# A change to a kernel

A Trainium2 kernel in raw Bass. Each change is traced through the code before it is run; then its result is given, and at the end why.

## The inputs

From the reference program:

~~~python
kernel_name = 'mk_conv_preact_d1_conv_nchw64_r2_933e22'
~~~

The reference program's inputs, by name, type and shape:

~~~text
x: float32 [4, 32, 128, 128]
L0_conv_qw: float32 [32, 32, 3, 3]
L0_conv_qb: float32 [32]
L0_conv_kw: float32 [32, 32, 3, 3]
L0_conv_kb: float32 [32]
L0_conv_vw: float32 [32, 32, 3, 3]
L0_conv_vb: float32 [32]
L0_conv_gq: float32 [128]
L0_conv_bq: float32 [128]
L0_conv_gk: float32 [128]
L0_conv_bk: float32 [128]
L0_conv_gv: float32 [128]
L0_conv_bv: float32 [128]
L0_conv_bias_table: float32 [225, 8]
L0_conv_proj_w: float32 [128, 128]
L0_conv_proj_b: float32 [128]
L0_conv_c1w: float32 [32, 32, 3, 3]
L0_conv_c1b: float32 [32]
L0_conv_c2w: float32 [32, 32, 3, 3]
L0_conv_c2b: float32 [32]
~~~

## The kernel

This version passes the check below. Parts that the changes do not touch are left out, as marked.

~~~python
from contextlib import ExitStack
import numpy as np
import concourse.bass as bass
from concourse import mybir
F32 = mybir.dt.float32
F16 = mybir.dt.float16
BF16 = mybir.dt.bfloat16
ALU = mybir.AluOpType
ACT = mybir.ActivationFunctionType
AX = mybir.AxisListType
P = 128
B, C, IMG = 4, 32, 128
WIN = 16
TS = WIN // 2
TOK = TS * TS
E = 4 * C
HEADS = 8
HD = E // HEADS
HP = HEADS // 2
NROW = IMG // WIN
NWIN = IMG // WIN
PAIRS = NROW * NWIN // 2
G = IMG // 2
NT = G * G
HROWS = WIN + 2
HALF = TS + 1
NPAIR = NWIN // 2
QKV = 3 * E
VW = 2 * HD + 1
GN_EPS = 1e-5
LN_EPS = 1e-5
SCALE = (C // HEADS) ** -0.5
XN_UP = 64.0
W_TOP = 16.0
F16_TOP = 60000.0
LN_BOUND = float(E) ** 0.5
GN_BOUND = float(IMG)
GQ, BQ, GK, BK, GV, BV, PB, C1B, EVEN, ODD, C2B, EVEN2, ODD2, WIN0, WIN1, GVP, GVP1, BVP, BVP1 = range(19)
NVEC = 19
# ... lines 40 to 43 left out
def conv_attention(nc, x_al, x_sh, wqkv, bqkv, bias_t, proj_t, vecs, w1, w2, ident, sel_mean, sel_ones, out):
    with ExitStack() as ctx:
        def sb(name, shape, dt=F32):
            return ctx.enter_context(nc.sbuf_tensor(name, shape, dt))
        def psum(name, shape, dt=F32):
            return ctx.enter_context(nc.psum_tensor(name, shape, dt))
        def sem(name):
            return ctx.enter_context(nc.semaphore(name))
        y_ps = [psum(f"y_ps{i}", [P, 512]) for i in range(2)]
        t_ps = psum("t_ps", [P, 2, 2, P])
        s_ps = psum("s_ps", [P, 2, 512])
# ... lines 55 to 71 left out
        projg = sb("projg", [P, 2, P])
# ... lines 73 to 106 left out
        xr = sb("xr", [P, G, G])
# ... lines 108 to 112 left out
        xf = [sb(f"xf{i}", [P, 512]) for i in range(T2N)]
        xs = [sb(f"xs{i}", [P, NPAIR, 2, HALF * 2 * TS]) for i in range(2)]
        xnf = [sb(f"xnf{i}", [P, NPAIR, 2, HALF * 2 * TS]) for i in range(2)]
        x_hi = [sb(f"x_hi{i}", [P, NPAIR, 2, HALF * 2 * TS], F16) for i in range(2)]
        x_lo = [sb(f"x_lo{i}", [P, NPAIR, 2, HALF * 2 * TS], F16) for i in range(2)]
        ot = [sb(f"ot{i}", [P, 512]) for i in range(2)]
        ln_st = [sb(f"ln_st{i}", [P, 3, 6]) for i in range(2)]
        ln_mv = [sb(f"ln_mv{i}", [P, 3, 2]) for i in range(2)]
# ... lines 121 to 163 left out
        image_scaled = sem("image_scaled")
        xr_begun = sem("xr_begun")
        xn_scales = sem("xn_scales")
        xn_raw = sem("xn_raw")
# ... lines 168 to 178 left out
        tr_done = sem("tr_done")
        qkt_done = sem("qkt_done")
        scores_done = sem("scores_done")
        biased = sem("biased")
        maxed = sem("maxed")
        shifted = sem("shifted")
        exped = sem("exped")
        ptr_done = sem("ptr_done")
        pt_copied = sem("pt_copied")
        pv_done = sem("pv_done")
        sums_inv = sem("sums_inv")
        normed = sem("normed")
        ot_done = sem("ot_done")
        ot_copied = sem("ot_copied")
        proj_done = sem("proj_done")
        xr_added = sem("xr_added")
        c1_done = sem("c1_done")
        gelu_done = sem("gelu_done")
# ... lines 197 to 205 left out
        HEAD = range(-5, 4)
        c_ps = [y_ps[0][:, :], y_ps[1][:, :], s_ps[:, 0, :], s_ps[:, 1, :]]
        def head(b, step, last=None):
            for i in HEAD:
                step(i, b * PAIRS, b * (PAIRS // 2), b * NROW, b * (NROW // 2), 0, b, last=last)
        def steps(e, b, step, followed):
            for i in range(HEAD.stop, PAIRS + 5):
                step(i, b * PAIRS, b * (PAIRS // 2), b * NROW, b * (NROW // 2), 0, b, followed)
        def rows_of(t, z):
            return t[:, :, z, 2 * TS * (1 - z):2 * TS * (TS + 1 - z)]
        def by_head(y):
            return y.rearrange("p (y h x) -> p h y x", y=2, h=HEADS)
        c1_in = {28: (0,), 29: (1,), 30: (2,), 31: (3,), 32: (4, 5), 33: (6, 7), 34: (8,), 35: (9,), 36: (10,)}
        t_bank = t_ps[:, :, :, :].rearrange("p t m n -> p (t m n)")
        c1_bank = [t_bank if t == 10 else c_ps[t % 2 if t < 4 else (t + 2) % 4] for t in range(T1N)]
        pt_bank = pt_ps[:, :, :].rearrange("p h n -> p (h n)")
        c2_bank = [c_ps[3], c_ps[2], pt_bank, o_bank[:, :], ox_ps[:, :], pt_bank, o_bank[:, :], ox_ps[:, :]]
        proj_bank = [[s_ps[:, w, 256:512] for w in range(2)] for r in range(6)]
        proj_bank += [[ox_ps[:, 0:256], t_bank[:, 0:256]], [ox_ps[:, 0:256], pt_bank[:, 0:256]]]
        c2_in = {-5: (0,), -4: (1,), -3: (2,), -2: (3,), -1: (4,), 0: (5,), 1: (6,), 2: (7,)}
        result_in = {-4: (0,), -3: (1,), -2: (2,), -1: (3,), 0: (4,), 1: (5,), 2: (6,), 3: (7,)}
# ... lines 227 to 233 left out
        def images(image):
            for b in range(B):
                image(b, b < B - 1)
        def has(n):
            return 0 <= n < PAIRS
        block = ctx.enter_context(nc.Block())
        @block.sync
        def _(sp):
            def load(dst, src, done):
                sp.dma_start(dst[tuple(slice(None) for _ in dst.shape)], src).then_inc(done, 16)
            for dst, src in ((wst, wqkv), (vec, vecs), (idf, ident), (bst, bqkv), (ones_f, sel_ones),
                             (selm, sel_mean)):
                load(dst, src, loaded_qkv)
            def load_image(b):
                for k in range(4):
                    cols = slice(NT // 4 * k, NT // 4 * (k + 1))
                    sp.dma_start(xst[:, cols], x_al[b, :, cols]).then_inc(loaded_xst[k], 16)
            def row(b, r):
                if r >= 2:
                    sp.wait_ge(xn_done, b * NROW + r)
                else:
                    sp.wait_ge(xn_done, b * NROW + 1)
                sp.dma_start(xs[r % 2][:, :, :, :], x_sh[b, :, r, :].rearrange("p (m z t) -> p m z t", m=NPAIR, z=2)).then_inc(
                    loaded_xs[r % 2], 16)
            def image(b, followed):
# ... lines 259 to 263 left out
                if followed:
                    sp.wait_ge(xr_begun, b * 4 + 5)
                    load_image(b + 1)
                    for r in range(4):
# ... lines 268 to 281 left out
        def _(v):
            n = [0]
            def link(ins):
                n[0] += 1
                ins.then_inc(setup_dve, 1)
                v.wait_ge(setup_dve, n[0])
            v.memset(neg_half[:, :], -0.5).then_inc(xr_begun, 1)
            v.memset(wait_slot[:, :], 0.0).then_inc(xn_done, 1)
            v.memset(q_aff[:, :, :], 0.0)
            v.memset(xn_aff[:, :], 0.0).then_inc(xr_added, ADD0)
            v.memset(pbias[:, :], 0.0).then_inc(y_ready, 1)
            v.memset(up[:, :], 0.0).then_inc(stored, 16)
# ... lines 294 to 297 left out
            def spread(n, lo, hi):
                v.wait_ge(spread_pe, 2 * n + 1)
                v.tensor_reduce(top[0:hi - lo, :], t_ps[0:hi - lo, 0, 0, :], AX.X, ALU.max).then_inc(topped, 1)
                v.wait_ge(topped, n + 1)
                v.tensor_scalar(top_diag[0:hi - lo, 0:hi - lo], idf[0:hi - lo, 0:hi - lo], top[0:hi - lo, 0:1], None,
                                ALU.mult).then_inc(amax_done, 1)
                v.wait_ge(spread_pe, 2 * n + 2)
                link(v.tensor_copy(amax_all[:, lo:hi], t_ps[:, 0, 0, 0:hi - lo]))
# ... lines 306 to 318 left out
            for t in range(3):
                cols = slice(E * t, E * (t + 1))
                v.tensor_scalar(bst[:, cols], bst[:, cols], cw[:, t:t + 1], None, ALU.mult).then_inc(bias_scaled, 1)
            link(v.tensor_tensor(eps_y[:, :], cw[:, :], cw[:, :], ALU.mult))
            def low_weights():
                for t in range(3):
                    cols = slice(E * t, E * (t + 1))
                    v.wait_ge(w_hi_done, t + 1)
                    v.scalar_tensor_tensor(w_lo[:, :, cols], wst[:, :, cols], sw[:, t:t + 1], w_hi[:, :, cols],
                                           ALU.mult, ALU.subtract).then_inc(weights_ready, 1)
            def qk_scales():
                for par in range(2):
                    v.tensor_scalar(q_aff[:, par, :], vec[:, GQ:BQ + 1], vec[:, EVEN + par:EVEN + par + 1], SCALE,
                                    ALU.mult, ALU.mult)
                    v.tensor_scalar(k_aff[:, par, :], vec[:, GK:BK + 1], vec[:, EVEN2 + par:EVEN2 + par + 1], None,
                                    ALU.mult)
                link(v.tensor_scalar(eps_y[:, :], eps_y[:, :], LN_EPS, None, ALU.mult))
            def largest():
                v.wait_ge(loaded_consts, 16 * 4)
                v.tensor_reduce(amax[:, A_PROJ:A_PROJ + 1], projw[:, :, :], AX.XY, ALU.max, apply_absolute_value=True)
                v.tensor_reduce(amax[:, A_C1:A_C1 + 1], w1s[:, :, :], AX.XY, ALU.max, apply_absolute_value=True)
                v.tensor_reduce(amax[:, A_C2:A_C2 + 1], w2s[:, :, :], AX.XY, ALU.max, apply_absolute_value=True).then_inc(
                    amax_done, 1)
            def conv_scales():
                spread(1, A_PROJ, A_C2 + 1)
                a_vec = lambda k: amax_all[:, A_VEC + k:A_VEC + k + 1]
                v.tensor_scalar(wtop[:, :], amax_all[:, A_C1:A_C2 + 1], 1e-15, None, ALU.max)
                link(v.scalar_tensor_tensor(vb[:, 0:1], a_vec(GV), LN_BOUND, a_vec(BV), ALU.mult, ALU.add))
                v.reciprocal(w_up[:, :], wtop[:, :])
                link(v.scalar_tensor_tensor(vb[:, 1:2], amax_all[:, A_PROJ:A_PROJ + 1], float(E), vb[:, 0:1],
                                            ALU.mult, ALU.mult))
                v.tensor_scalar(w_up[:, :], w_up[:, :], W_TOP, None, ALU.mult)
                link(v.scalar_tensor_tensor(bound[:, 0:1], vb[:, 1:2], GN_BOUND, a_vec(PB), ALU.add, ALU.add))
                link(v.tensor_scalar(bound[:, 1:2], bound[:, 0:1], wtop[:, 0:1], 9.0 * C, ALU.mult, ALU.mult))
                link(v.tensor_scalar(bound[:, 1:2], bound[:, 1:2], a_vec(C1B), 1e-10, ALU.add, ALU.max))
                link(v.reciprocal(up[:, :], bound[:, :]))
                link(v.tensor_scalar(up[:, :], up[:, :], F16_TOP, None, ALU.mult))
                v.tensor_scalar(x_down[:, :], bound[:, 0:1], 1.0 / F16_TOP, None, ALU.mult)
                link(v.tensor_tensor(y_up[:, :], up[:, :], w_up[:, :], ALU.mult))
                link(v.reciprocal(y_down[:, :], y_up[:, :]))
                for par in range(2):
                    v.tensor_scalar(projg[:, par, :], projw[:, par, :], vec[:, GVP + par:GVP + par + 1], up[:, 0:1],
                                    ALU.mult, ALU.mult)
                v.wait_ge(setup_pe, 1)
                v.tensor_scalar(pbias[:, :], pt_ps[:, 0, 0:1], vec[:, PB:PB + 1], up[:, 0:1], ALU.add, ALU.mult).then_inc(
                    c_scales, 1)
                v.wait_ge(c_scales, 1)
            def low_conv_weights():
                for j, (w, hi, lo) in enumerate(((w1s, w1_hi, w1_lo), (w2s, w2_hi, w2_lo))):
                    v.wait_ge(c_hi_done, j + 1)
                    v.scalar_tensor_tensor(lo[:, :, :], w[:, :, :], w_up[:, j:j + 1], hi[:, :, :], ALU.mult,
                                           ALU.subtract).then_inc(c_scaled, 1)
            def stats(b, j):
                if j % 2 == 0:
                    v.wait_ge(loaded_xst[j // 2], 16 * b + 16)
                ins = v.bn_stats(gst[:, j, :], xst[:, 512 * j:512 * (j + 1)])
                if j == 7:
                    ins.then_inc(gn_chain, 1)
            def moments(b):
                v.wait_ge(gn_chain, b * 7 + 1)
                v.tensor_copy(wait_slot[:, :], vec[:, 0:1])
                v.bn_aggr(gmv[:, :], gst[:, :, :]).then_inc(gn_dve, 1)
            def mean_scale(b):
                v.wait_ge(gn_pe, b * 2 + 1)
                v.tensor_copy(gm[:, 0:1], t_ps[:, 0, 0, 0:1]).then_inc(gn_chain, 1)
                v.wait_ge(gn_chain, b * 7 + 2)
                v.tensor_tensor(gm[:, 1:2], gmv[:, 0:1], gm[:, 0:1], ALU.subtract).then_inc(gn_chain, 1)
                v.wait_ge(gn_chain, b * 7 + 3)
                v.scalar_tensor_tensor(gm[:, 2:3], gm[:, 1:2], gm[:, 1:2], gmv[:, 1:2], ALU.mult, ALU.add).then_inc(
                    gn_dve, 1)
            def variance(b):
                v.wait_ge(gn_pe, b * 2 + 2)
                v.tensor_scalar(gm[:, 3:4], t_ps[:, 0, 0, 0:1], GN_EPS, None, ALU.add).then_inc(gn_dve, 1)
            def row_scales(b):
                v.wait_ge(gn_pool, b + 1)
                v.tensor_scalar(xn_aff[:, 0:1], gm[:, 4:5], XN_UP, None, ALU.mult).then_inc(gn_chain, 1)
                v.wait_ge(gn_chain, b * 7 + 4)
                v.scalar_tensor_tensor(xn_aff[:, 1:2], gm[:, 0:1], -1.0, xn_aff[:, 0:1], ALU.mult, ALU.mult).then_inc(
                    xn_scales, 1)
            def start_scales(b):
                v.tensor_tensor(gm[:, 7:8], gm[:, 4:5], up[:, 0:1], ALU.mult).then_inc(gn_chain, 1)
                v.wait_ge(gn_chain, b * 7 + 5)
                v.tensor_tensor(gm[:, 5:6], gm[:, 0:1], gm[:, 7:8], ALU.mult).then_inc(gn_chain, 1)
                v.wait_ge(gn_chain, b * 7 + 6)
                v.tensor_tensor(gm[:, 6:7], pbias[:, :], gm[:, 5:6], ALU.subtract).then_inc(gn_chain, 1)
                v.wait_ge(gn_chain, b * 7 + 7)
            def row(r, r0):
                v.wait_ge(xn_raw, r0 + (r + 1))
                t = xnf[r % 2][:, :, :, :].rearrange("p m z (n t) -> p (m z n) t", t=2 * TS)
                v.memset(t[0:C, :, 0:2], 0.0)
                v.memset(t[3 * C:4 * C, :, 2 * TS - 2:2 * TS], 0.0).then_inc(xn_done, 1)
            def low(b, t):
                rows = slice(T1R * t, T1R * (t + 1))
                v.wait_ge(gelu_done, b * T1N + (t + 1))
                v.tensor_scalar(h_hi[:, rows, :], hst[t % 6][:, :, :], up[:, 1:2], None, ALU.mult).then_inc(
                    h_hi_done, 1)
                v.wait_ge(h_hi_done, b * T1N + (t + 1))
                v.scalar_tensor_tensor(h_lo[:, rows, :], hst[t % 6][:, :, :], up[:, 1:2], h_hi[:, rows, :],
                                       ALU.mult, ALU.subtract).then_inc(h_split, 1)
            def border(b, done, zeros):
                v.wait_ge(h_split, b * T1N + done)
                for h in (h_hi, h_lo):
                    if done == T1N:
                        rows, edge = slice(T1R * BORDER1, G + 1), h[0:64, G:G + 1, :]
                    else:
                        rows, edge = slice(0, T1R * BORDER1), h[64:128, 0:1, :]
                    ins = v.memset(edge, 0.0)
                ins.then_inc(h_rows, 1)
                v.wait_ge(h_rows, b * 2 + zeros)
                for h in (h_hi, h_lo):
                    for q in range(4):
                        out_of = 0 if q % 2 else G
                        ins = v.memset(h[32 * q:32 * q + 32, rows, out_of:out_of + 1], 0.0)
                ins.then_inc(h_border, 1)
            def step(i, p0, h0, r0, rr0, row0, b=None, followed=False, last=None):
                if followed and i == PAIRS - 2:
                    mean_scale(b + 1)
                if followed and i == PAIRS - 1:
                    variance(b + 1)
                if followed and i == PAIRS + 1:
                    for r in range(2):
                        row(r, (b + 1) * NROW)
                if has(i + 5):
                    m = i + 5
                    v.wait_ge(conv_done, p0 + (m + 1))
                    if m >= 2:
                        v.wait_ge(ln_scales, p0 + (m - 1))
                    for t in range(3):
                        ins = v.bn_stats(ln_st[m % 2][:, t, :], y_ps[m % 2][:, E * t:E * (t + 1)])
                    ins.then_inc(ln_stats, 1)
                    v.wait_ge(ln_stats, p0 + (m + 1))
                    v.tensor_copy(wait_slot[:, :], vec[:, 0:1])
                    for t in range(3):
                        ins = v.bn_aggr(ln_mv[m % 2][:, t, :], ln_st[m % 2][:, t, :])
                    ins.then_inc(ln_moments, 1)
                if last is not None and i == HEAD.start:
                    for t in range(BORDER1, T1N):
                        low(last, t)
                    border(last, T1N, 2)
                if last is not None:
                    for t in result_in.get(i, ()):
                        sum_input(last, t)
                        result(last, t)
                if has(i):
                    v.wait_ge(scores_done, p0 + (i + 1))
                    if i >= 4:
                        v.wait_ge(ptr_done, p0 + (i - 3))
                    v.tensor_tensor(sc[i % 4][:, :, :, :].rearrange("p (a h) k w -> p a (h k w)", a=2),
                                    s_ps[:, :, 0:256], biasS[:, :, :], ALU.add).then_inc(biased, 1)
                if has(i):
                    v.wait_ge(biased, p0 + (i + 1))
                    if i >= 2:
                        v.wait_ge(shifted, p0 + (i - 1))
                    v.tensor_reduce(mx[i % 2][:, :, :], sc[i % 4][:, :, :, :].rearrange("p h k w -> p h w k"), AX.X,
                                    ALU.max).then_inc(maxed, 1)
                if has(i - 2):
                    m = i - 2
                    v.wait_ge(ptr_done, p0 + (m + 1))
                    if m >= 2:
                        v.wait_ge(pv_done, p0 + (m - 1))
                    v.tensor_copy(pt[m % 2][:, :, :], pt_ps[:, :, :]).then_inc(pt_copied, 1)
                if i % 4 == 1 and 2 <= (i + 11) // 4 < NROW:
                    row((i + 11) // 4, r0)
                if has(i - 3):
                    m = i - 3
                    v.wait_ge(pv_done, p0 + (m + 1))
                    v.reciprocal(rs[m % 2][:, :, :], o_ps[:, :, :, VW - 1]).then_inc(sums_inv, 1)
                    v.wait_ge(sums_inv, p0 + (m + 1))
                    if m >= 4:
                        v.wait_ge(ot_done, p0 + (m - 3))
                    for par in range(2):
                        q = slice(64 * par, 64 * par + 64)
                        ins = v.tensor_tensor(
                            on[m % 4][q, :, :, :],
                            o_ps[q, :, :, HD * par:HD * (par + 1)].rearrange("p h w d -> p w h d"),
                            rs[m % 2][q, :, :].rearrange("p h w -> p w h").unsqueeze(3).to_broadcast(
                                [64, 2, HP, HD]),
                            ALU.mult)
                    ins.then_inc(normed, 1)
                if i % 4 == 0 and i >= 8:
                    r = (i - 8) // 4
                    v.wait_ge(proj_done, r0 + (r + 1))
                    if i == 8:
                        v.wait_ge(xr_begun, b * 4 + 5)
                    rows = xr[:, TS * r:TS * (r + 1), :].rearrange("p i (m w j) -> p w (i m) j", w=2, j=TS)
                    if r < 6:
                        v.tensor_tensor(rows, rows, s_ps[:, :, 256:512].rearrange("p w (n j) -> p w n j", j=TS),
                                        ALU.add).then_inc(xr_added, 1)
                    else:
                        for w in range(2):
                            ins = v.tensor_tensor(rows[:, w, :, :], rows[:, w, :, :],
                                                  proj_bank[r][w].rearrange("p (n j) -> p n j", j=TS), ALU.add)
                        ins.then_inc(xr_added, 1)
                if followed:
                    for j in stats_in.get(i, ()):
                        stats(b + 1, j)
                    if i == PAIRS - 4:
                        moments(b + 1)
                for t in low_in.get(i, ()):
                    low(b, t)
                if followed and i == PAIRS - 1:
                    row_scales(b + 1)
                    start_scales(b + 1)
            def sum_input(b, t):
                v.wait_ge(xf_biased, b * T2N + (t + 1))
                v.scalar_tensor_tensor(xf[t][:, :], xr[:, T2R * t:T2R * (t + 1), :].rearrange("p i j -> p (i j)"),
                                       x_down[:, 0:1], xf[t][:, :], ALU.mult, ALU.add).then_inc(xr_summed, 1)
            def result(b, t):
                v.wait_ge(c2_done, b * T2N + (t + 1))
                v.wait_ge(xr_summed, b * T2N + (t + 1))
                v.scalar_tensor_tensor(xf[t][:, :], c2_bank[t], y_down[:, 1:2], xf[t][:, :], ALU.mult,
                                       ALU.add).then_inc(y_ready, 1)
            def image(b, followed):
                steps(v, b, step, followed)
                low(b, 9)
                border(b, BORDER1, 1)
                if followed:
                    head(b + 1, step, b)
                else:
                    for t in range(BORDER1, T1N):
                        low(b, t)
                    border(b, T1N, 2)
                    for t in range(T2N):
                        sum_input(b, t)
                        result(b, t)
            qk_scales()
            low_weights()
            for j in range(8):
                stats(0, j)
            moments(0)
            mean_scale(0)
            variance(0)
            row_scales(0)
            row(0, 0)
            row(1, 0)
            largest()
            conv_scales()
            start_scales(0)
# ... lines 557 to 560 left out
        def _(pool):
            for t in v_bd:
                pool.memset(t[:, :, :, :], 0.0)
            for t in x_hi + x_lo:
                pool.memset(t[:, :, 0, 0:2 * TS], 0.0)
                pool.memset(t[:, :, 1, 2 * TS * TS:2 * TS * HALF], 0.0)
            for t in (xr_hi, xr_lo):
                for k in (0, G + 1):
# ... lines 569 to 579 left out
            def bias_link(ins):
                n[0] += 1
                ins.then_inc(bias_split, 1)
                pool.wait_ge(bias_split, n[0])
# ... lines 584 to 587 left out
            def inverse(b):
                pool.wait_ge(gn_dve, b * 3 + 3)
                pool.tensor_tensor(gm[:, 4:5], gm[:, 3:4], neg_half[:, 0:1], ALU.pow).then_inc(gn_pool, 1)
            def low(r, z, p0, r0, first=False):
                pool.wait_ge(xhi_done, (r0 + r) * 2 + z + 1)
                if r >= 2 or not first:
                    pool.wait_ge(conv_done, p0 + (4 * r - 4))
                pool.tensor_tensor(rows_of(x_lo[r % 2], z), rows_of(xnf[r % 2], z), rows_of(x_hi[r % 2], z),
                                   ALU.subtract).then_inc(xlo_done, 1)
            def split(b, r):
                pool.wait_ge(xr_hi_done, b * NROW + (r + 1))
                rows = slice(TS * r + 1, TS * (r + 1) + 1)
                pool.tensor_tensor(xr_lo[:, rows, 1:G + 1], xr[:, TS * r:TS * (r + 1), :], xr_hi[:, rows, 1:G + 1],
                                   ALU.subtract).then_inc(xr_split, 1)
            def step(i, p0, h0, r0, rr0, row0, b=None, followed=False, last=None):
                if has(i + 5):
                    m = i + 5
                    j = m % 2
                    pool.wait_ge(ln_moments, p0 + (m + 1))
                    if m >= 2:
                        pool.wait_ge(ln_v, p0 + (m - 1))
                    pool.tensor_tensor(ln_ve[j][:, :], ln_mv[j][:, :, 1], eps_y[:, :], ALU.add)
                    pool.tensor_scalar(ln_nm[j][:, :], ln_mv[j][:, :, 0], -1.0, None, ALU.mult).then_inc(
                        ln_var_eps, 1)
# ... lines 612 to 627 left out
                if 2 <= (i + 8) // 4 < NROW:
                    for z in ((0,), (1,), (), ())[i % 4]:
                        low((i + 8) // 4, z, p0, r0)
                for r in split_in.get(i, ()):
                    split(b, r)
                if followed and i == PAIRS - 1:
                    inverse(b + 1)
                if followed and PAIRS + 1 <= i < PAIRS + 3:
                    for z in range(2):
                        low(i - PAIRS - 1, z, (b + 1) * PAIRS, (b + 1) * NROW)
            def image(b, followed):
                steps(pool, b, step, followed)
                split(b, NROW - 1)
                if followed:
                    head(b + 1, step, b)
# ... lines 643 to 649 left out
        def _(act):
            act.wait_ge(w_scaled, 1)
            for t in range(3):
                cols = slice(E * t, E * (t + 1))
                act.activation(w_hi[:, :, cols], wst[:, :, cols], ACT.Identity, scale=sw[:, t:t + 1]).then_inc(
                    w_hi_done, 1)
            act.wait_ge(zeroed, 2)
            def row(r, r0, rr0, first=False):
                act.wait_ge(loaded_xs[r % 2], (rr0 + (r // 2 + 1)) * 16)
                if not first:
                    act.wait_ge(xlo_done, (r0 + (r - 1)) * 2)
                act.activation(xnf[r % 2][:, :, :, :], xs[r % 2][:, :, :, :], ACT.Identity, scale=xn_aff[:, 0:1],
                               bias=xn_aff[:, 1:2]).then_inc(xn_raw, 1)
            def high(r, z, p0, r0, first=False):
                act.wait_ge(xn_done, r0 + (r + 1) + 1)
                if r >= 2 or not first:
                    act.wait_ge(conv_done, p0 + (4 * r - 4))
                act.activation(rows_of(x_hi[r % 2], z), rows_of(xnf[r % 2], z), ACT.Copy).then_inc(xhi_done, 1)
            def gelu(b, t, src, **scaled):
                act.activation(hst[t % 6][:, :, :], src, ACT.Gelu, **scaled).then_inc(gelu_done, 1)
            def c1_tile(t):
                return c1_bank[t][:, 0:T1R * (G + 1)].rearrange("p (i j) -> p i j", i=T1R)
            def c1_out(b, t):
                act.wait_ge(c1_done, b * T1N + (t + 1))
                if t >= 6:
                    act.wait_ge(h_split, b * T1N + (t - 5))
                gelu(b, t, c1_tile(t), scale=y_down[:, 0:1], bias=vec[:, C1B:C1B + 1])
            def split(b, r):
                act.wait_ge(xr_added, b * NROW + (r + 1) + ADD0)
                act.activation(xr_hi[:, TS * r + 1:TS * (r + 1) + 1, 1:G + 1], xr[:, TS * r:TS * (r + 1), :],
                               ACT.Copy).then_inc(xr_hi_done, 1)
            def start_xr(k):
                act.activation(xr[:, G // 4 * k:G // 4 * (k + 1), :].rearrange("p i j -> p (i j)"),
                               xst[:, NT // 4 * k:NT // 4 * (k + 1)],
                               ACT.Identity, scale=gm[:, 7:8], bias=gm[:, 6:7]).then_inc(xr_begun, 1)
            def step(i, p0, h0, r0, rr0, row0, b=None, followed=False, last=None):
                if i % 4 == 0 and i >= 8:
                    r = (i - 8) // 4
                    act.wait_ge(ot_done, p0 + (4 * r + 4))
                    if r >= 2:
                        act.wait_ge(proj_done, r0 + (r - 1))
                    act.activation(ot[r % 2][:, :], ox_ps[:, :], ACT.Copy).then_inc(ot_copied, 1)
                if i % 4 == 1 and 2 <= (i + 11) // 4 < NROW:
                    row((i + 11) // 4, r0, rr0)
                if 2 <= (i + 9) // 4 < NROW and (i + 1) % 4 < 2:
                    high((i + 9) // 4, (i + 1) % 4, p0, r0)
                if i % 2 == 0 and has(i + 2):
                    h = (i + 2) // 2
                    act.wait_ge(tr_done, p0 + (2 * h + 2))
                    if h >= 2:
                        act.wait_ge(scores_done, p0 + (2 * h - 2))
                    for par in range(2):
                        act.activation(q_m[h % 2][:, :, :, par, :], t_ps[:, 0, :, :].rearrange("p a (t w) -> p a w t", w=2),
                                       ACT.Identity, scale=q_aff[:, par, 0:1], bias=q_aff[:, par, 1:2])
                    for par in range(2):
                        ins = act.activation(k_m[h % 2][:, :, :, par, :],
                                             t_ps[:, 1, :, :].rearrange("p a (t w) -> p a w t", w=2), ACT.Identity,
                                             scale=k_aff[:, par, 0:1], bias=k_aff[:, par, 1:2])
                    ins.then_inc(qkt_done, 1)
                if has(i + 5):
                    m = i + 5
# ... lines 711 to 728 left out
                if has(i):
                    act.wait_ge(shifted, p0 + (i + 1))
                    act.activation(sc[i % 4][:, :, :, :], sc[i % 4][:, :, :, :], ACT.Exp).then_inc(exped, 1)
                if i == PAIRS + 4:
                    split(b, NROW - 1)
                for t in c1_in.get(i, ()):
                    if t < RAW1:
                        act.wait_ge(c1_done, b * T1N + (t + 1))
                        act.activation(hst[t][:, :, :], c1_tile(t), ACT.Identity, scale=y_down[:, 0:1],
                                       bias=vec[:, C1B:C1B + 1]).then_inc(h_raw, 1)
                    else:
                        if t == RAW1:
                            act.wait_ge(h_raw, b * RAW1 + RAW1)
# ... lines 742 to 746 left out
                for t in bias_in.get(i, ()):
                    biased_input(b, t)
                if i == PAIRS and followed:
                    act.wait_ge(xn_scales, b + 2)
                    for r in range(2):
                        row(r, (b + 1) * NROW, (b + 1) * (NROW // 2))
                    for z in range(2):
                        high(0, z, (b + 1) * PAIRS, (b + 1) * NROW)
                if i == PAIRS + 1 and followed:
                    for z in range(2):
                        high(1, z, (b + 1) * PAIRS, (b + 1) * NROW)
                if i in start_in:
                    if last is not None:
# ... lines 760 to 763 left out
            def biased_input(b, t):
                if t == 0:
                    act.wait_ge(xf_loaded, b * (T2N * 16) + T2N * 16)
                act.activation(xf[t][:, :], xf[t][:, :], ACT.Identity, bias=vec[:, C2B:C2B + 1]).then_inc(xf_biased, 1)
            def image(b, followed):
                steps(act, b, step, followed)
                for t in range(11, T1N):
                    c1_out(b, t)
                act.activation(wait_exp[:, :], vec[:, 0:1], ACT.Exp)
                if followed:
                    head(b + 1, step, b)
# ... lines 775 to 787 left out
        def _(pe):
            def spread(n, lo, hi):
                pe.wait_ge(amax_done, 2 * n + 1)
                pe.transpose(t_ps[0:hi - lo, 0, 0, :], amax[:, lo:hi], idf[:, :]).then_inc(spread_pe, 1)
                pe.wait_ge(amax_done, 2 * n + 2)
                pe.matmul(t_ps[:, 0, 0, 0:hi - lo], ones_r[0:hi - lo, :], top_diag[0:hi - lo, 0:hi - lo], start=True,
                          stop=True).then_inc(spread_pe, 1)
            def mean_of_proj():
                pe.wait_ge(loaded_consts, 16 * 4)
                for par in range(2):
                    ins = pe.matmul(pt_ps[:, 0, 0:1], projw[0:64, par, :], vec[0:64, BVP + par:BVP + par + 1],
                                    start=par == 0, stop=par == 1)
                ins.then_inc(setup_pe, 1)
            def mean_of_phases(b, n, of):
                pe.wait_ge(gn_dve, b * 3 + n)
                pe.matmul(t_ps[:, 0, 0, 0:1], selm[:, :], of, start=True, stop=True).then_inc(gn_pe, 1)
            def c1(b, t):
                if t == 0:
                    pe.wait_ge(c_scaled, 2)
                pe.wait_ge(xr_split, b * NROW + min((T1R * (t + 1) - 1) // TS, NROW - 1) + 1)
                if t < 2:
                    pe.wait_ge(ln_v, b * PAIRS + PAIRS - 1 + t)
                elif t < RAW1:
                    pe.wait_ge(h_raw, b * RAW1 + (t - 1))
                elif t < 6:
                    pe.wait_ge(biased, b * PAIRS + PAIRS)
                elif t < 8:
                    pe.wait_ge(h_raw, b * RAW1 + (t - 3))
                elif t == 10:
                    if b < B - 1:
                        pe.wait_ge(gn_dve, (b + 1) * 3 + 3)
                    else:
                        pe.wait_ge(qkt_done, (b + 1) * (PAIRS // 2))
                else:
                    pe.wait_ge(gelu_done, b * T1N + (t - 3))
                for a in range(4):
                    ay, ax = a // 2, a % 2
                    for n, (ww, xx) in enumerate(((w1_hi, xr_hi), (w1_hi, xr_lo), (w1_lo, xr_hi))):
                        ins = pe.matmul(c1_bank[t][:, 0:T1R * (G + 1)], ww[:, a, :],
                                        xx[:, T1R * t + ay:T1R * (t + 1) + ay, ax:ax + G + 1],
                                        start=(a == 0 and n == 0), stop=(a == 3 and n == 2))
                ins.then_inc(c1_done, 1)
            def by_feature(m, p0, r0, last=None):
                if has(m):
                    pe.wait_ge(normed, p0 + (m + 1))
                    if m == PAIRS - 4:
                        pe.wait_ge(xr_added, r0 + m // 4 + ADD0)
                    elif m % 4 == 0 and m >= 4:
                        pe.wait_ge(ot_copied, r0 + m // 4)
                    pe.transpose(ox_ps[:, P * (m % 4):P * (m % 4 + 1)], on[m % 4][:, :, :, :].rearrange(
                        "p w h d -> p (w h d)"), idf[:, :]).then_inc(ot_done, 1)
            def step(i, p0, h0, r0, rr0, row0, b=None, followed=False, last=None):
                if has(i + 5):
                    m = i + 5
                    r, s = m // 4, m % 4
                    if s == 0:
                        pe.wait_ge(xlo_done, (r0 + (r + 1)) * 2)
                    if m >= 2:
                        pe.wait_ge(ln_v, p0 + (m - 1))
                    elif last is not None:
                        pe.wait_ge(gelu_done, last * T1N + (7, 12)[m])
                    y = y_ps[m % 2][:, 0:QKV]
                    pe.matmul(y, ones_b[0:96, :], b_parts[0:96, :], start=True, stop=False)
                    for a in range(4):
                        cols = {0: slice(0, E // 2), 3: slice(E // 2, E)}.get(a, slice(0, E))
                        for xx, ww in ((x_hi, w_hi), (x_hi, w_lo), (x_lo, w_hi)):
                            ins = pe.matmul(y.rearrange("p (t e) -> p t e", t=3)[:, :, cols],
                                            xx[r % 2][:, s, a % 2, 2 * TS * (a // 2):2 * TS * (a // 2 + TS)],
                                            ww[:, a, :].rearrange("p (t e) -> p t e", t=3)[:, :, cols],
                                            start=False, stop=(a == 3 and xx is x_lo))
                    ins.then_inc(conv_done, 1)
                if last is not None:
                    if i == HEAD.start:
                        c1(last, 11)
                        c1(last, 12)
                    for t in c2_in.get(i, ()):
                        c2(last, t)
                if i < PAIRS + 4:
                    for t in c1_in.get(i, ()):
                        c1(b, t)
                if has(i + 3):
                    m = i + 3
                    pe.wait_ge(ln_qk, p0 + (m + 1))
                    if m % 2 == 0 and m >= 2:
                        pe.wait_ge(qkt_done, h0 + m // 2)
                    if m == 0 and last is not None:
                        pe.wait_ge(gelu_done, last * T1N + 11)
                    for t in range(2):
                        ins = pe.transpose(t_ps[:, t, m % 2, :], qk_n[m % 2][:, t, :], idf[:, :])
                    ins.then_inc(tr_done, 1)
                if has(i):
                    h = i // 2
                    pe.wait_ge(qkt_done, h0 + (h + 1))
                    if i == 0 and last is not None:
                        pe.wait_ge(y_ready, last * T2N + 2 + 1)
                    if i >= 1:
                        pe.wait_ge(biased, p0 + i)
                    if i % 4 == 1 and 9 <= i < 32:
                        pe.wait_ge(xr_added, r0 + (i - 9) // 4 + 1 + ADD0)
                    for w in range(2):
                        for half in range(2):
                            rows = slice(64 * half, 64 * half + 64)
                            out = s_ps[:, half, 0:256].rearrange("p (h k w) -> p h k w", h=2, w=2)
                            ins = pe.matmul(out[:, :, :, w],
                                            q_m[h % 2][rows, i % 2, w, :, :].rearrange("p a t -> p (a t)"),
                                            k_m[h % 2][rows, i % 2, w, :, :], start=True, stop=True)
                    ins.then_inc(scores_done, 1)
                if has(i - 2):
                    m = i - 2
                    pe.wait_ge(exped, p0 + (m + 1))
                    if m == 0 and last is not None:
                        pe.wait_ge(y_ready, last * T2N + 6 + 1)
                    if m >= 1:
                        pe.wait_ge(pt_copied, p0 + m)
                    for g in range(HP):
                        ins = pe.transpose(pt_ps[:, g, :], sc[m % 4][:, g, :, :].rearrange("p k w -> p (k w)"),
                                           idf[:, :])
                    ins.then_inc(ptr_done, 1)
                if has(i - 3):
                    m = i - 3
                    pe.wait_ge(pt_copied, p0 + (m + 1))
                    if m == 0 and last is not None:
                        pe.wait_ge(y_ready, last * T2N + 7 + 1)
                    if m >= 1:
                        pe.wait_ge(normed, p0 + m)
                    for g in range(HP):
                        ins = pe.matmul(o_ps[:, g, :, :].rearrange("p w d -> p (w d)"), pt[m % 2][:, g, :],
                                        v_bd[m % 8][:, g, :, :].rearrange("p w d -> p (w d)"),
                                        start=True, stop=True)
                    ins.then_inc(pv_done, 1)
                if i % 4 == 0 and i >= 8:
                    r = (i - 8) // 4
                    pe.wait_ge(ot_copied, r0 + (r + 1))
                    if r < 6:
                        pe.wait_ge(biased, p0 + (i + 1))
                    if r == 6:
                        pe.wait_ge(qkt_done, h0 + PAIRS // 2)
                    if r == 7:
                        pe.wait_ge(pt_copied, p0 + PAIRS)
                    for par in range(2):
                        for w in range(2):
                            half = slice(64 * w, 64 * w + 64)
                            ins = pe.matmul(proj_bank[r][w].rearrange("p (i m j) -> p i m j", i=TS, m=NPAIR),
                                            projg[half, par, :],
                                            ot[r % 2][half, :].rearrange("p (m a i j) -> p a i m j", m=NPAIR, a=2, i=TS)[
                                                :, par, :, :, :], start=par == 0, stop=par == 1)
                    ins.then_inc(proj_done, 1)
                if i == PAIRS + 4:
                    for t in c1_in[i]:
                        c1(b, t)
                if i == 4 and b > 0:
                    pe.wait_ge(y_ready, (b - 1) * T2N + T2N + 1)
                if i % 4 == 1:
                    by_feature(i - 5, p0, r0)
                if i % 4 > 0:
                    by_feature(i - 4, p0, r0)
                if followed and i == PAIRS - 3:
                    pe.wait_ge(qkt_done, h0 + PAIRS // 2)
                    mean_of_phases(b + 1, 1, gmv[:, 0:1])
                if followed and i == PAIRS - 2:
                    mean_of_phases(b + 1, 2, gm[:, 2:3])
            def c2(b, t):
                if t == 0:
                    pe.wait_ge(h_border, b * 2 + 1)
                if T2R * (t + 1) + 1 > T1R * BORDER1:
                    pe.wait_ge(h_border, b * 2 + 2)
                if t < 2:
                    pe.wait_ge(gelu_done, b * T1N + (10, 13)[t])
                elif t == 2:
                    pe.wait_ge(xr_added, b * NROW + NROW + ADD0)
                elif t == 3:
                    pe.wait_ge(normed, b * PAIRS + PAIRS)
                elif t == 4:
                    pe.wait_ge(xr_added, b * NROW + NROW + ADD0)
                else:
                    pe.wait_ge(y_ready, b * T2N + (t - 2) + 1)
                for a in range(4):
                    ay, ax = a // 2, a % 2
                    for n, (ww, hh) in enumerate(((w2_hi, h_hi), (w2_hi, h_lo), (w2_lo, h_hi))):
                        ins = pe.matmul(c2_bank[t], ww[:, a, :],
                                        hh[:, T2R * t + ay:T2R * (t + 1) + ay, ax:ax + G],
                                        start=(a == 0 and n == 0), stop=(a == 3 and n == 2))
                ins.then_inc(c2_done, 1)
            def image(b, followed):
                steps(pe, b, step, followed)
                if followed:
                    head(b + 1, step, b)
                else:
                    c1(b, 11)
                    c1(b, 12)
                    for t in range(T2N):
                        c2(b, t)
# ... lines 980 to 991 left out
def _phases(n):
    p = np.arange(P)
    return p // (2 * C), p // C % 2, p % C
def _group_weights(w, e_out, shift):
    py, px, ci = _phases(P)
    oy, ox, co = e_out
    wp = np.zeros((P, 4, len(co)), w.dtype)
    for a in range(4):
        ky = (2 * (a // 2) + shift[0] * py[:, None] + shift[1] * oy[None, :] + shift[2]) + 0 * co[None, :]
        kx = (2 * (a % 2) + shift[0] * px[:, None] + shift[1] * ox[None, :] + shift[2]) + 0 * co[None, :]
        ok = (ky >= 0) & (ky < 3) & (kx >= 0) & (kx < 3)
        k, m = np.nonzero(ok)
        wp[k, a, m] = w[co[m], ci[k], ky[k, m], kx[k, m]]
    return wp
def _row_weights(w, e_out):
    col, ci = np.divmod(np.arange(P), C)
    oy, ox, co = e_out
    wp = np.zeros((P, 4, len(co)), w.dtype)
    for a in range(4):
        ky = a - oy[None, :] + 0 * ci[:, None]
        kx = col[:, None] - ox[None, :]
        k, m = np.nonzero((ky >= 0) & (ky < 3) & (kx >= 0) & (kx < 3))
        wp[k, a, m] = w[co[m], ci[k], ky[k, m], kx[k, m]]
    return wp
def kernel(**inputs):
    import concourse.bacc as _bacc
    from concourse.bass_utils import run_bass_kernel_spmd as _run
    arrays, outputs = _lay_out(inputs)
    nc = _bacc.Bacc("TRN2", target_bir_lowering=False, num_devices=1)
    args = {n: nc.dram_tensor(f"in_{n}_dram", a.shape, mybir.dt.from_np(a.dtype), kind="ExternalInput").ap()
            for n, a in arrays.items()}
    out = nc.dram_tensor("out_0_dram", (B, P, NT), F32, kind="ExternalOutput").ap()
    conv_attention(nc, out=out, **args)
    r = _run(nc, [{f"in_{n}_dram": a for n, a in arrays.items()}], core_ids=[0])
    y = r.results[0]["out_0_dram"].reshape(B, 2, 2, C, G, G)
    return np.ascontiguousarray(y.transpose(0, 3, 4, 1, 5, 2)).reshape(B, C, IMG, IMG)
def _lay_out(inputs):
# ... lines 1029 to 1033 left out
    win[..., 1:-1, 1:-1] = x.reshape(B, C, NROW, WIN, NWIN, WIN).transpose(0, 1, 2, 4, 3, 5)
    x_sh = np.stack([win[..., c:c + 2 * TS:2] for c in range(4)], axis=1)
    x_sh = x_sh.reshape(B, 4, C, NROW, NPAIR, 2, HALF, 2, TS).transpose(0, 1, 2, 3, 4, 7, 6, 8, 5)
    x_sh = np.ascontiguousarray(x_sh).reshape(B, P, NROW, NWIN * HROWS * TS)
    e = np.arange(E)
    order = list(range(HP))
    hd, py, c4, px = np.unravel_index(e, (HEADS, 2, HD // 4, 2))
    f_nat = (hd * (HD // 4) + c4) * 4 + py * 2 + px
    py, hd, c4, px = np.unravel_index(e, (2, HEADS, HD // 4, 2))
    e_qk = (py, px, hd * (HD // 4) + c4)
    hd_v = 2 * np.array(order)[hd // 2] + hd % 2
    e_v = (py, px, hd_v * (HD // 4) + c4)
    r_v = np.concatenate([f_nat[HD * (2 * hp + par):HD * (2 * hp + par + 1)] for par in range(2) for hp in order])
    e_ph = _phases(P)
    e_m = e_ph[2] * 4 + e_ph[0] * 2 + e_ph[1]
# ... lines 1049 to 1053 left out
    w2 = _group_weights(g["c2w"], e_ph, (-1, -1, 1))
    pos = np.stack(np.meshgrid(np.arange(TS), np.arange(TS), indexing="ij")).reshape(2, -1)
    rel = pos[:, :, None] - pos[:, None, :] + TS - 1
    full = g["bias_table"][rel[0] * (2 * TS - 1) + rel[1]]
    bias_t = np.stack([full[:, :, [2 * hp + par for hp in order]] for par in range(2)])
    bias_t = bias_t.transpose(0, 1, 3, 2)[..., None]
    bias_t = np.broadcast_to(bias_t, (2, TOK, HP, TOK, 2))
# ... lines 1061 to 1063 left out
    by_par = [np.tile(g[n][r_v].reshape(2, 64), 2) for n in ("gv", "bv")]
# ... lines 1065 to 1078 left out
~~~

## The check

Each version is built for the chip and then run in the instruction-level simulator with its race detector on. The run must end, and the outputs must be finite and agree with the reference within bounds. A version can fail by a data race, a semaphore race, a deadlock, NaN or inf, wrong values, a read of memory that it has not written, or a refusal by the build. The simulator fills memory that was never written with NaN and refuses most reads of bytes that still belong to an earlier tile.

## Change 1, to the kernel above

~~~diff
--- before.py
+++ after.py
@@ -471,6 +471,20 @@
                         v.wait_ge(shifted, p0 + (i - 1))
                     v.tensor_reduce(mx[i % 2][:, :, :], sc[i % 4][:, :, :, :].rearrange("p h k w -> p h w k"), AX.X,
                                     ALU.max).then_inc(maxed, 1)
+                if i % 4 == 0 and i >= 8:
+                    r = (i - 8) // 4
+                    v.wait_ge(proj_done, r0 + (r + 1))
+                    if i == 8:
+                        v.wait_ge(xr_begun, b * 4 + 5)
+                    rows = xr[:, TS * r:TS * (r + 1), :].rearrange("p i (m w j) -> p w (i m) j", w=2, j=TS)
+                    if r < 6:
+                        v.tensor_tensor(rows, rows, s_ps[:, :, 256:512].rearrange("p w (n j) -> p w n j", j=TS),
+                                        ALU.add).then_inc(xr_added, 1)
+                    else:
+                        for w in range(2):
+                            ins = v.tensor_tensor(rows[:, w, :, :], rows[:, w, :, :],
+                                                  proj_bank[r][w].rearrange("p (n j) -> p n j", j=TS), ALU.add)
+                        ins.then_inc(xr_added, 1)
                 if has(i - 2):
                     m = i - 2
                     v.wait_ge(ptr_done, p0 + (m + 1))
@@ -495,20 +509,6 @@
                                 [64, 2, HP, HD]),
                             ALU.mult)
                     ins.then_inc(normed, 1)
-                if i % 4 == 0 and i >= 8:
-                    r = (i - 8) // 4
-                    v.wait_ge(proj_done, r0 + (r + 1))
-                    if i == 8:
-                        v.wait_ge(xr_begun, b * 4 + 5)
-                    rows = xr[:, TS * r:TS * (r + 1), :].rearrange("p i (m w j) -> p w (i m) j", w=2, j=TS)
-                    if r < 6:
-                        v.tensor_tensor(rows, rows, s_ps[:, :, 256:512].rearrange("p w (n j) -> p w n j", j=TS),
-                                        ALU.add).then_inc(xr_added, 1)
-                    else:
-                        for w in range(2):
-                            ins = v.tensor_tensor(rows[:, w, :, :], rows[:, w, :, :],
-                                                  proj_bank[r][w].rearrange("p (n j) -> p n j", j=TS), ALU.add)
-                        ins.then_inc(xr_added, 1)
                 if followed:
                     for j in stats_in.get(i, ()):
                         stats(b + 1, j)
@@ -875,6 +875,23 @@
                     for t in range(2):
                         ins = pe.transpose(t_ps[:, t, m % 2, :], qk_n[m % 2][:, t, :], idf[:, :])
                     ins.then_inc(tr_done, 1)
+                if i % 4 == 0 and i >= 8:
+                    r = (i - 8) // 4
+                    pe.wait_ge(ot_copied, r0 + (r + 1))
+                    if r < 6:
+                        pe.wait_ge(biased, p0 + i)
+                    if r == 6:
+                        pe.wait_ge(qkt_done, h0 + PAIRS // 2)
+                    if r == 7:
+                        pe.wait_ge(pt_copied, p0 + PAIRS)
+                    for par in range(2):
+                        for w in range(2):
+                            half = slice(64 * w, 64 * w + 64)
+                            ins = pe.matmul(proj_bank[r][w].rearrange("p (i m j) -> p i m j", i=TS, m=NPAIR),
+                                            projg[half, par, :],
+                                            ot[r % 2][half, :].rearrange("p (m a i j) -> p a i m j", m=NPAIR, a=2, i=TS)[
+                                                :, par, :, :, :], start=par == 0, stop=par == 1)
+                    ins.then_inc(proj_done, 1)
                 if has(i):
                     h = i // 2
                     pe.wait_ge(qkt_done, h0 + (h + 1))
@@ -915,23 +932,6 @@
                                         v_bd[m % 8][:, g, :, :].rearrange("p w d -> p (w d)"),
                                         start=True, stop=True)
                     ins.then_inc(pv_done, 1)
-                if i % 4 == 0 and i >= 8:
-                    r = (i - 8) // 4
-                    pe.wait_ge(ot_copied, r0 + (r + 1))
-                    if r < 6:
-                        pe.wait_ge(biased, p0 + (i + 1))
-                    if r == 6:
-                        pe.wait_ge(qkt_done, h0 + PAIRS // 2)
-                    if r == 7:
-                        pe.wait_ge(pt_copied, p0 + PAIRS)
-                    for par in range(2):
-                        for w in range(2):
-                            half = slice(64 * w, 64 * w + 64)
-                            ins = pe.matmul(proj_bank[r][w].rearrange("p (i m j) -> p i m j", i=TS, m=NPAIR),
-                                            projg[half, par, :],
-                                            ot[r % 2][half, :].rearrange("p (m a i j) -> p a i m j", m=NPAIR, a=2, i=TS)[
-                                                :, par, :, :, :], start=par == 0, stop=par == 1)
-                    ins.then_inc(proj_done, 1)
                 if i == PAIRS + 4:
                     for t in c1_in[i]:
                         c1(b, t)
~~~

### Trace

1. Hunks, in order.
   - DVE `step`, addition: the `xr` add (waits `proj_done`, and `xr_begun` at i=8; reads `proj_bank[r]`, increments `xr_added`) now stands after the max and before `pt_copied` of pair i-2.
   - DVE `step`, removal: the same block leaves its place after `normed` of pair i-3.
   - PE `step`, addition: the projection (reads `ot[r % 2]`, `projg`; writes `proj_bank[r]`) now stands after the transposes of pair i+3 and before the scores of pair i. Its wait for r < 6 becomes `biased >= p0 + i`.
   - PE `step`, removal: the old block with `biased >= p0 + (i + 1)`, after `pv_done`.

2. Is `p0 + i` enough for the shared banks? PAIRS is 32. At i=8, r=0, the last scores in `s_ps[:, :, 0:256]` belong to pair 7; their reader makes `biased` p0+8. The new wait asks exactly p0+8. At i=28 it asks p0+28, the read of pair 27. Scores i are not yet issued, so i+1 would have been circular. No DVE read of these banks remains open.

3. Is the previous projection still unread? Rows 0 to 5 use `s_ps[:, w, 256:512]`. Scores at i=9, 13, ..., 29 wait `xr_added >= r0 + (i - 9) // 4 + 1 + ADD0`: row 0 at i=9, row 5 at i=29. Thus the i=12 projection follows row 0's read. That wait also keeps PE out of both banks while DVE reads row r in step i.

4. Do scores i, now issued after the projection, damage it? Columns are disjoint. Their `start=True` clears bits of the whole bank, but the Trainium skill's PSUM page says data stays, and both `par` passes precede them. The projection's start likewise clears bits only of finished, already read scores. Row tiles: projection w=0 uses rows 0-63 into bank 0, w=1 rows 64-127 into bank 1; scores use `half` identically. One bank therefore never gets two different row tiles from these neighbours.

5. Can PE starve at `ot_copied >= r0 + r + 1`? ACT needs `ot_done` p0+4r+4. For r=0 that is pair 3, from `by_feature(i - 4)` at PE i=7; its `normed` comes from DVE step 6. ACT copies at the top of step 8. Its exp in step 7 needs the max of pair 7, already in DVE step 7. Nothing here needs scores 8.

6. Can DVE starve? In step 8 it has passed `scores_done` p0+9, and the projection precedes those scores on PE. `xr_begun` comes from ACT `start_xr`; the body around `start_in` is partly left out, but the printed `start_xr` instruction reads `xst` and `gm`, neither produced by `pt_copied` of pair 6. PE's next dependence on the delayed DVE work is `pv` of pair 6 at i=9, after DVE has moved on.

7. Row 6, i=32: banks are `ox_ps` and `t_bank`. There are no scores, but the projection now precedes `ptr` of pair 30 and `pv` of pair 29. The old place followed a `pt_copied` p0+30 wait, which covered DVE's `variance(b + 1)` read of `t_ps` in step 31. Is that read now uncovered? At i=32 PE first runs `c1(b, 4)` with `pe.wait_ge(biased, b * PAIRS + PAIRS)`. That increment is DVE step 31 work issued after the variance at its top, and the PSUM page calls VectorE's queue strict FIFO. Furthermore, variance fires `gn_dve`, and ACT's exp of pair 31 sits before `ot_copied` of row 6. ACT's last `t_ps` reads are closed by `qkt_done`.

8. Reads of row 6: `by_feature(28)` at i=33 waits `xr_added` r0+7+ADD0 before touching `ox_ps`; tile 10 enters `t_bank` only at i=36, after `xr_split` of row 6. `ot_copied` 7 orders the `ox_ps` copy before the projection.

9. Row 7, i=36: `has(36)`, `has(34)` and `has(33)` are all false, so the move changes no order. `pt_copied` p0+32 stays.

10. Does anything use `xr_added` as proof of `normed` or `pt_copied`? `ptr`, `pv` and `by_feature` each wait on their own semaphores. `c2` at t=2 uses row 7, unchanged. `c1(b, 4)` and `c1(b, 5)` enter the `s_ps` banks after scores 29 waited for row 5. Operands and engines are unchanged.

11. Forecast: no fault is found. The riskiest new access is the row 6 write to `t_bank` against the variance read, closed by the `biased` wait in `c1`; for rows 0 to 5 it is the `s_ps` write, closed by `pe.wait_ge(biased, p0 + i)`. A pass is expected.

Verdict before the run: it passes the check (chance of passing: 93 in 100).

### Result

The version passed the check. It also gave the right result on a Trainium2 chip.

## Why change 1 passed

A near version failed with a data race:

~~~text
PsumBankConflict: PSUM bank conflict (core 0): DVE READ(s_ps) and the earlier PE WRITE(s_ps) both use PSUM bank 3, partitions 0-31, and nothing orders them: the earlier instruction is PE instruction #301 and engine DVE is only synchronized with PE instructions through #298.
Prior Instruction I-8925 :  PE Matmult out=[dt.float32@s_ps_set+1:[[1024, 128], [2, 128]]] in=[dt.float32@k_m0_set+128:[[512, 64], [1, 128]], dt.float32@q_m0_set+128:[[512, 64], [1, 128]]] start_tensor_calc=True stop_tensor_calc=True tile_size=(64, 128) tile_position=(0, 0) 
[cut]
~~~

From that version to this one:

~~~diff
--- before.py
+++ after.py
@@ -460,4 +460,16 @@
                         sum_input(last, t)
                         result(last, t)
+                if has(i):
+                    v.wait_ge(scores_done, p0 + (i + 1))
+                    if i >= 4:
+                        v.wait_ge(ptr_done, p0 + (i - 3))
+                    v.tensor_tensor(sc[i % 4][:, :, :, :].rearrange("p (a h) k w -> p a (h k w)", a=2),
+                                    s_ps[:, :, 0:256], biasS[:, :, :], ALU.add).then_inc(biased, 1)
+                if has(i):
+                    v.wait_ge(biased, p0 + (i + 1))
+                    if i >= 2:
+                        v.wait_ge(shifted, p0 + (i - 1))
+                    v.tensor_reduce(mx[i % 2][:, :, :], sc[i % 4][:, :, :, :].rearrange("p h k w -> p h w k"), AX.X,
+                                    ALU.max).then_inc(maxed, 1)
                 if i % 4 == 0 and i >= 8:
                     r = (i - 8) // 4
@@ -474,16 +486,4 @@
                                                   proj_bank[r][w].rearrange("p (n j) -> p n j", j=TS), ALU.add)
                         ins.then_inc(xr_added, 1)
-                if has(i):
-                    v.wait_ge(scores_done, p0 + (i + 1))
-                    if i >= 4:
-                        v.wait_ge(ptr_done, p0 + (i - 3))
-                    v.tensor_tensor(sc[i % 4][:, :, :, :].rearrange("p (a h) k w -> p a (h k w)", a=2),
-                                    s_ps[:, :, 0:256], biasS[:, :, :], ALU.add).then_inc(biased, 1)
-                if has(i):
-                    v.wait_ge(biased, p0 + (i + 1))
-                    if i >= 2:
-                        v.wait_ge(shifted, p0 + (i - 1))
-                    v.tensor_reduce(mx[i % 2][:, :, :], sc[i % 4][:, :, :, :].rearrange("p h k w -> p h w k"), AX.X,
-                                    ALU.max).then_inc(maxed, 1)
                 if has(i - 2):
                     m = i - 2
~~~

The easiest place to break is the DVE read of `s_ps[:, :, 256:512]` for rows 0 to 5. PE now issues the scores of pair i straight after the projection, into `s_ps[:, half, 0:256]`: the same two banks, other columns. At i = 8, 12, ..., 28 those scores have no `xr_added` wait, and `proj_done` says nothing about them. What orders them is DVE's `v.wait_ge(scores_done, p0 + (i + 1))`, which stands before the `xr` add.

The near version differs only in having the `xr` add before that wait. Its message fits: DVE is synchronized through PE #298, likely the last projection matmul. The scores follow as w=0/half 0, w=0/half 1, w=1/half 0, so #301 would be the third, matching `s_ps_set+1`, rows 0-63 and the even-slot `q_m0`. The message does not print i.

The deciding rule is in the message and in the Trainium skill's PSUM page: guard by bank and quadrant, not by address. After the wait, the next scores are held by `pe.wait_ge(xr_added, r0 + (i - 9) // 4 + 1 + ADD0)`.

The trace in hindsight. The forecast was right. No single step closed the real risk: step 6 notes that DVE "has passed `scores_done` p0+9", but only against starvation.

Step 3 is false: "That wait also keeps PE out of both banks while DVE reads row r in step i." The `xr_added` wait stands at i % 4 == 1. The scores of step i = 8 carry none; `scores_done` orders them.

Step 6 is false: "PE's next dependence on the delayed DVE work is `pv` of pair 6". At i=9, `ptr` of pair 7 comes earlier and waits for `pt_copied` p0+7.

Step 11 names `pe.wait_ge(biased, p0 + i)` as the closing line for `s_ps`; that covers only the earlier read.

Step 6 admits the partly unseen `start_in` body; step 8 needs unprinted `T1R`. The pass settles the starvation doubts.

To carry over. When a matmul into a PSUM bank is moved ahead of another PE write to that bank, check that the reader of the first waits for the second as well, or that the second waits for the reader, even with disjoint columns.
